# A change to a kernel

A Trainium2 kernel in raw Bass. Each change is traced through the code before it is run; then its result is given, and at the end why.

## The inputs

From the reference program:

~~~python
kernel_name = 'mk_adaln_ffn_d4_seqx_r4_9a1552'
~~~

The reference program's inputs, by name, type and shape:

~~~text
x: float32 [4, 512, 512]
fside_BxSxS_0: float32 [4, 512, 512]
cond_512: float32 [4, 128]
L0_cond_w: float32 [512]
L0_cond_u: float32 [512]
L0_ffn_w_router: float32 [512, 16]
L0_ffn_we1: float32 [16, 512, 256]
L0_ffn_we3: float32 [16, 512, 256]
L0_ffn_we2: float32 [16, 256, 512]
L0_ffn_ws1: float32 [512, 1024]
L0_ffn_ws3: float32 [512, 1024]
L0_ffn_ws2: float32 [1024, 512]
L1_cond_w: float32 [512]
L1_cond_u: float32 [512]
L1_ffn_w_router: float32 [512, 128]
L1_ffn_w_gate: float32 [512, 2048]
L1_ffn_w_up: float32 [512, 2048]
L1_ffn_w_down: float32 [256, 512]
L1_ffn_amplitudes: float32 [128, 8, 2]
L1_ffn_expert_scale: float32 [128]
L1_ffn_shared_w_gate: float32 [512, 512]
L1_ffn_shared_w_up: float32 [512, 512]
L1_ffn_shared_w_down: float32 [512, 512]
L2_cond_w: float32 [512]
L2_cond_u: float32 [512]
L2_ffn_w1: float32 [2048, 512]
L2_ffn_b1: float32 [2048]
L2_ffn_w2: float32 [512, 2048]
L2_ffn_b2: float32 [512]
L3_cond_w: float32 [512]
L3_cond_u: float32 [512]
L3_ffn_w_gate: float32 [2048, 512]
L3_ffn_w_up: float32 [2048, 512]
L3_ffn_w_down: float32 [512, 2048]
~~~

## The kernel

This version passes the check below. Parts that the changes do not touch are left out, as marked.

~~~python
import concourse.bass as bass
from concourse import mybir
F32 = mybir.dt.float32
F32R = mybir.dt.float32r
BF16 = mybir.dt.bfloat16
FP8 = mybir.dt.float8e4
U32 = mybir.dt.uint32
ALU = mybir.AluOpType
ACT = mybir.ActivationFunctionType
AX = mybir.AxisListType
RADD = bass.bass_isa.ReduceOp.add
P = 128
D = 512
C = D // P
NB = 4
S = 512
T = NB * S
Q = S // P
E0, K0 = 16, 4
E1, KB, K1 = 128, 8, 4
HU = 256
# ... lines 22 to 24 left out
BLOCK = 32
MAGIC = 12582912.0
# ... lines 27 to 32 stand in the diff
def alone(engine, passed):
    engine.nop().then_inc(passed, 1)
def adaln_ffn_kernel(nc, A, out):
    place = [16512]
    def sb(name, shape, dt, at=None):
        size = 1
        for k in shape[1:]:
            size *= k
        size *= {F32: 4, F32R: 4, U32: 4, BF16: 2, FP8: 1}[dt]
        size = (size + 31) // 32 * 32
        if at is None:
            at = place[0]
            place[0] += size
        return nc.alloc_sbuf_tensor_at(name, shape, dt, offset=at)
    def sem(name):
        return nc.alloc_semaphore(name)
# ... lines 49 to 54 stand in the diff
    wq_gate = dram("wq_gate", [F, D], BF16)
    wq_up = dram("wq_up", [F, D], BF16)
    wq_down = dram("wq_down", [F, D], BF16)
    wq1 = dram("wq1", [F, D], BF16)
    wq2 = dram("wq2", [F, D], BF16)
    XT = sb("XT", [P, C, T], F32)
    ident = sb("ident", [P, P], F32)
# ... lines 62 to 68 stand in the diff
    wmean = sb("wmean", [P, 2], F32)
    both = place[0]
    Z = [sb("Zh", [P, C, T], F32R), sb("Zl", [P, C, T], F32R)]
    w1_at = place[0] + 2 * 6 * 2 * HU * 4
    W = [[sb(f"W{u}{p}", [P, 6, 2 * HU], F32R) for p in "hl"] for u in range(2)]
# ... lines 74 to 76 left out
    nat = [sb(f"nat{u}", [P, Q, D], F32, at=g_at + u * Q * D * 4) for u in range(2)]
    Ssum = sb("Ssum", [P, 2, T], F32, at=g_at)
# ... lines 79 to 84 left out
    pw = sb("pw", [P, D // BLOCK], F32)
    iv = sb("iv", [P, D // BLOCK], F32)
# ... lines 87 to 104 stand in the diff
        n = 4
        for k in shape[1:]:
            n *= k
        here[0] += (n + 31) // 32 * 32
        return t
    condb = ax("condb", [P, NB * P])
    wv_in = ax("w_in", [P, 4, C])
    uv_in = ax("u_in", [P, 4, C])
    tf = ax("tf", [P, NB])
# ... lines 114 to 119 stand in the diff
    prb = [ax(f"prb{b}", [P, Q, E1 + 4]) for b in range(NB)]
    lg_at = here[0]
    rep = ax("rep", [P, Q, E1 + 4])
    cwt = ax("cwt", [P, Q, P])
    cw0 = ax("cw0", [P, P])
    cwT = ax("cwT", [P, S])
    ckT = ax("ckT", [KB, S])
    here[0] = max(here[0], lg_at + NB * S * 4)
    lgT = [sb(f"lgT{b}", [P, S], F32, at=lg_at + b * S * 4) for b in range(NB)]
    top = ax("top", [P, Q, 8])
    mx = ax("mx", [P, NB, Q])
    sm = ax("sm", [P, Q])
    rs = ax("rs", [P, Q])
    s4 = ax("s4", [P, Q])
    r4 = ax("r4", [P, Q])
    es = ax("es", [P, E1])
    amp = ax("amp", [P, KB, 2])
    mix = ax("mix", [P, KB])
    mixn = ax("mixn", [P, KB])
    mixs = ax("mixs", [P, 2])
# ... lines 140 to 176 left out
    bank = [nc.alloc_psum_tensor(f"bank{i}", [P, 512], F32) for i in range(8)]
    hbk = [[bank[0], bank[1]], [bank[2], bank[3]]]
# ... lines 179 to 181 left out
    s_passed = {e: sem(f"s_passed_{e}") for e in ("dve", "act", "pool", "sp")}
    s_small = sem("s_small")
    s_id = sem("s_id")
    s_tab = sem("s_tab")
# ... lines 186 to 188 left out
    s_fev = sem("s_fev")
    s_xev = sem("s_xev")
    s_fst = [sem("s_fst0"), sem("s_fst1")]
# ... lines 192 to 204 stand in the diff
    s_sgm = sem("s_sgm")
    s_zm = sem("s_zm")
# ... lines 207 to 332 left out
    LAYS = {0: 0, 1: 1, 2: 2, 4: 3, 5: 4, 6: 5}
# ... lines 334 to 359 left out
    def tail_sp(sp):
        sp.wait_ge(s_x, ALLX)
        sp.wait_ge(s_wst, 16 * 80)
        def load_ratio(l, dst, i, done):
            b, q = i // Q, i % Q
            src = ratios[l, b * C:(b + 1) * C, :, q * P:(q + 1) * P].rearrange("c p t -> p c t")
            sp.dma_start(dst[:, :, :], src).then_inc(done, 16)
# ... lines 367 to 374 left out
        for k, (dst, src) in enumerate([(w2T, rows(wq2)), (gT, wq_gate), (uT, wq_up), (dT, rows(wq_down))]):
            sp.dma_start_transpose(dst[:, :, :], src).then_inc(s_wT, 16)
# ... lines 377 to 390 left out
    def tail_dve(v):
        v.wait_ge(s_x, ALLX)
        v.memset(magic[:, :], MAGIC).then_inc(s_mg, 1)
        def body(t, slot, stages):
# ... lines 395 to 404 left out
            def quantise_z():
# ... lines 406 to 412 left out
                v.tensor_scalar(qz[:, :], tq[:, :], MAGIC, 127.0, ALU.subtract, ALU.min).then_inc(s_qz, 1)
# ... lines 414 to 418 left out
            if "B" in stages:
                for k in range(HC):
                    v.wait_ge(s_hp, HC * i + k + 1)
                    hk = hh[:, k * D:(k + 1) * D]
                    v.scalar_tensor_tensor(hk, bh[k % 2][:, :], sb2[:, 4:5], b1b[:, k * D:(k + 1) * D], ALU.mult, ALU.add).then_inc(s_hv, 1)
# ... lines 424 to 431 left out
                v.reciprocal(stB[:, 12:13], stB[:, 5:6]).then_inc(s_hs, 1)
                own_b(v.tensor_scalar(stB[:, 7:8], stB[:, 5:6], wmean[:, 1:2], None, ALU.mult))
            for k in range(HC):
# ... lines 435 to 440 left out
                if "C" in stages and k == 0:
# ... lines 442 to 450 left out
                    v.reciprocal(bz[3][:, :], bz[2][:, :]).then_inc(s_bz, 1)
                if "E" in stages and k == 0:
                    v.wait_ge(s_op3, e + 1)
                    v.tensor_tensor(tile_x(e), chan(bo), tile_x(e), ALU.add).then_inc(s_yo, 1)
# ... lines 455 to 458 left out
                if "B" in stages and k < 2:
# ... lines 460 to 462 left out
                    v.tensor_scalar(qh[:, part], hh[:, part], MAGIC, 127.0, ALU.subtract, ALU.min).then_inc(s_qh, 1)
# ... lines 464 to 467 left out
            if "D" in stages:
# ... lines 469 to 474 left out
                v.reciprocal(bi[3][:, :], bi[2][:, :]).then_inc(s_m3, 1)
# ... lines 476 to 490 left out
            if "B" in stages:
                v.wait_ge(s_op2, i + 1)
                v.scalar_tensor_tensor(tile_x(i), chan(bo), stB[:, 7:8], tile_x(i), ALU.mult, ALU.add).then_inc(s_x2, 1)
        passes(v, body)
    def tail_act(act):
# ... lines 496 to 498 left out
        def begin(n):
# ... lines 500 to 503 left out
            for c4 in range(C):
                last = act.activation(xcol[:, c4, :], XT[:, c4, bass.ds(n * P, P)], ACT.Identity, bias=b2c[:, c4:c4 + 1])
            last.then_inc(s_xc, 1)
        def body(t, slot, stages):
# ... lines 508 to 510 left out
            if "A" in stages:
# ... lines 512 to 515 left out
                act.activation(tile_x(a), chan(bx), ACT.Copy).then_inc(s_xk, 1)
# ... lines 517 to 523 left out
            for k in range(HC):
# ... lines 525 to 528 left out
                if "E" in stages and k in (0, 2):
                    u = k // 2
                    act.wait_ge(s_t8, 2 * e + u + 1)
                    act.activation(ibT[:, u * HT:(u + 1) * HT, :].rearrange("p c t -> p (c t)"), bf(bq), ACT.Copy).then_inc(s_e8, 1)
            if "D" in stages:
                act.activation(warm[:, 1:2], magic[:, 0:1], ACT.Silu)
            for k in range(HC):
# ... lines 536 to 539 left out
                if "B" in stages and k < 2:
                    part = slice(k * HH, (k + 1) * HH)
                    act.wait_ge(s_hs, i + 1)
                    act.activation(hh[:, part], hh[:, part], ACT.Identity, bias=magic[:, 0:1], scale=stB[:, 12:13]).then_inc(s_ht, 1)
            if "A" in stages:
                act.wait_ge(s_t3, a + 1)
                act.activation(qzT[:, :, :].rearrange("p c t -> p (c t)"), bf(bq)[:, 0:D], ACT.Copy).then_inc(s_e3, 1)
            if "C" in stages:
                act.wait_ge(s_t6, c + 1)
                act.activation(mzT[:, :, :].rearrange("p c t -> p (c t)"), bf(bz_t)[:, 0:D], ACT.Copy).then_inc(s_e6, 1)
            if "B" in stages:
                for u in range(2):
                    act.wait_ge(s_t4, 2 * i + u + 1)
                    act.activation(qhT[:, u * HT:(u + 1) * HT, :].rearrange("p c t -> p (c t)"), bf((bq, bz_t)[u]), ACT.Copy).then_inc(s_e4, 1)
            act.activation(warm[:, 0:1], magic[:, 0:1], ACT.Sigmoid)
        passes(act, body)
    def tail_pool(g):
        g.wait_ge(s_x, ALLX)
        half = slice(NI // 2, NI)
        def ratio_mult(n, slot):
            g.wait_ge(s_sg2, n + 1)
            g.wait_ge(s_r2[slot], 8 * (n - slot) + 16)
            g.tensor_tensor(z2T[:, :, :], z2T[:, :, :], r2[slot][:, :, :], ALU.mult).then_inc(s_z2, 1)
# ... lines 563 to 584 left out
    def tail_pe(pe):
# ... lines 586 to 590 left out
        def body(t, slot, stages):
# ... lines 592 to 599 left out
            for k in range(HC):
# ... lines 601 to 615 left out
                if "C" in stages and k == 1:
# ... lines 617 to 620 left out
                    pe.wait_ge(s_r3[1 - slot], 8 * (c - (1 - slot)) + 16)
                    turn(lambda n: r3[1 - slot][:, n, :], C, bx, ident, s_t5)
            if "E" in stages:
                pe.wait_ge(s_wT, 16 * 5)
                pe.wait_ge(s_x2, min(t, NT) if isinstance(t, int) else t)
# ... lines 626 to 668 left out
    def _(sp):
        vec = lambda name: A[name].rearrange("(c p) -> p c", p=P)
        with nc.allow_non_contiguous_dma("channel tables, once"):
            sp.dma_start(condb[:, :], A["cond_512"].rearrange("(o b) k -> o (b k)", o=1).to_broadcast([P, NB * P])).then_inc(s_small, 16)
# ... lines 673 to 675 left out
        def portion(parts, r, q, slot):
            at_least(sp, s_wlo, q - 1)
            if not isinstance(q, int):
                alone(sp, s_passed["sp"])
            for where, src in parts[r]:
                dst = raw[slot][:, where:where + 1, :] if isinstance(where, int) else raw[slot][:, :, where]
                sp.dma_start(dst, src).then_inc(s_raw[slot], 16)
# ... lines 683 to 687 left out
        def load_batch(b):
            for kind in range(2):
                at_least(sp, s_tr, 8 * (b - 1) + 4 * (kind + 1))
                sp.dma_start(nat[kind][:, :, :], src_of[kind][b].rearrange("(q p) d -> p q d", p=P)).then_inc(s_nat[kind], 16)
        load_batch(0)
        unit(shared0_pool(0), 0, 0, 2)
        load_batch(1)
# ... lines 695 to 701 stand in the diff
                portion(w_parts(shared0_pool(0)), 2, 2, 0)
        for u in range(1, 3):
# ... lines 704 to 711 stand in the diff
            pick = lambda w: w[bass.ds(e, 1)].rearrange("o d h -> (o d) h")
            return (pick(A["L0_ffn_we1"]), pick(A["L0_ffn_we3"]), pick(A["L0_ffn_we2"]))
        def store_cw(b):
            sp.wait_ge(s_rev[2], b + 1)
            for q in range(Q):
                sp.dma_start(cw_rows[:, b * S + q * P:b * S + (q + 1) * P], cwT[32 * q:32 * q + E0, 0:P]).then_inc(s_cst, 16)
# ... lines 718 to 726 left out
        def along(j, s8):
            first = sum(len(ALONG[s]) for s in range(s8))
            for k, (kind, name, a) in enumerate(ALONG[s8]):
# ... lines 730 to 732 left out
                alone(sp, s_passed["sp"])
                at_least(sp, s_ab, N_AB * j + idx - n_mx)
                alone(sp, s_passed["sp"])
                sp.dma_start(wt[:, :], w_rows[name].rearrange("(i p) f -> i p f", p=P)[bass.ds(2 * j + a, 1)].rearrange("o p f -> (o p) f")).then_inc(s_wt, 16)
                if kind == "mx":
                    sp.wait_ge(s_wq, N_MX * j + n_mx + 1)
                    alone(sp, s_passed["sp"])
                    sp.dma_start(w_to[name].rearrange("(i p) f -> i p f", p=P)[bass.ds(2 * j + a, 1)].rearrange("o p f -> (o p) f"), wo[:, :]).then_inc(s_wst, 16)
        def cw_load(rows, row, tt, n, slot):
            sp.wait_ge(s_g, 2 * n - 2 * CW_SLOTS + 2)
            alone(sp, s_passed["sp"])
            src = rows[bass.ds(row, 1), tt * S:(tt + 1) * S].to_broadcast([P, S])
            sp.dma_start(cwb[slot][:, :], src).then_inc(s_cwb[slot], 16)
        def ahead_cw(rows, n0, j, s8, last):
            m8 = s8 + 1
            if m8 < 8 or not last:
                cw_load(rows, 2 * (j + m8 // 8) + m8 % 8 // 4, m8 % 4, n0 + 8 * j + m8, m8 % CW_SLOTS)
        portion(w_parts(expert_pool(1)), 0, 15, 1)
        cw_load(cw_rows, 0, 0, 16, 0)
        def expert_pair(j, last):
# ... lines 753 to 760 stand in the diff
                    portion(w_parts(pool), tt, 15 + 6 * nj + 3 * par + tt, (15 + 3 * par + tt) % 2)
                ahead_cw(cw_rows, 16, j, s8, last)
                if s8 - 1 in LAYS:
                    k = LAYS[s8 - 1]
                    sp.wait_ge(s_rat, NB * C + 6 * j + k + 1)
                    sp.dma_start(ratios[k % 3, bass.ds(2 * j + k // 3, 1)].rearrange("o p f -> (o p) f"), ro[k % 2][:, :]).then_inc(s_rst[k % 2], 16)
                along(j, s8)
        expert_pair(0, False)
        with sp.Fori(1, E0 // 2 - 1) as j:
            expert_pair(j, False)
        expert_pair(E0 // 2 - 1, True)
        sp.wait_ge(s_rst[0], 16 * 24)
        sp.wait_ge(s_rst[1], 16 * 24)
        def load_ratios1(lo, hi):
            for i in range(lo, hi):
                if i >= 2:
                    sp.wait_ge(s_zm, NB * C + i - 1)
                sp.dma_start(ro[i % 2][:, :], ratios[0, i]).then_inc(s_rld[i % 2], 16)
# ... lines 779 to 787 left out
        sp.wait_ge(s_kt[0], 16 * 8)
        sp.dma_start(rw_raw[:, :, :], A["L1_ffn_w_router"].rearrange("(c p) e -> p c e", p=P)).then_inc(s_rwl, 16)
        sp.dma_start(es[:, :], A["L1_ffn_expert_scale"].rearrange("(o e) -> o e", o=1).to_broadcast([P, E1])).then_inc(s_rwl, 16)
# ... lines 791 to 801 left out
        def base_pair(j, last, name, first):
            for s8 in range(8):
                ahead_cw(ck_rows, NK, j, s8, last)
                nj, npar, ntt = j + (s8 + 1) // 8, (s8 + 1) % 8 // 4, (s8 + 1) % 4
                if ntt < 2 and not (last and s8 in (3, 4, 7)):
                    q = PQK + 4 * nj + 2 * npar + 2 + ntt
                    portion(w_parts(base_pool(2 * nj + npar + 1)), ntt, q, ntt % 2)
                elif last and s8 == 4:
# ... lines 810 to 813 left out
                view = lambda w: w.rearrange("(i p) f -> i p f", p=P)[bass.ds(8 * (j - first) + s8, 1)].rearrange("o p f -> (o p) f")
                sp.wait_ge(s_wq, 48 + 8 * j + s8)
                alone(sp, s_passed["sp"])
                sp.dma_start(wt[:, :], view(w_rows[name])).then_inc(s_wt, 16)
                sp.wait_ge(s_wq, 48 + 8 * j + s8 + 1)
                alone(sp, s_passed["sp"])
# ... lines 820 to 823 left out
        sp.wait_ge(s_wst, 16 * (48 + 8 * (HALF_PAIRS + 1)))
        sp.dma_start_transpose(w1T[:, :, :], wq1).then_inc(s_wT, 16)
# ... lines 826 to 856 stand in the diff
        v.tensor_reduce(tf[:, :], condb[:, :].rearrange("p (b k) -> p b k", k=P), AX.X, ALU.add).then_inc(s_tab, 1)
        v.wait_ge(s_taba, 3)
        v.tensor_scalar(hb_[:, :], tf[:, :], 0.5, 0.5, ALU.mult, ALU.add).then_inc(s_tab, 1)
        v.tensor_scalar(cb4[:, :], tf[:, :], 0.2, 0.8, ALU.mult, ALU.add).then_inc(s_tab, 1)
        v.wait_ge(s_tab, 3)
# ... lines 862 to 894 stand in the diff
            if ready is not None:
                v.wait_ge(s_scw, ready)
                v.tensor_tensor(sg[m][:, :], sg[m][:, :], hbk[m][1][:, :], ALU.mult).then_inc(s_g, 1)
            else:
                v.wait_ge(s_silu, 2 * n + m + 1)
                v.scalar_tensor_tensor(sg[m][:, :], sg[m][:, :], scale, hbk[m][1][:, :], ALU.mult, ALU.mult).then_inc(s_g, 1)
        def add_out(n, tt):
            for d in range(C):
                v.wait_ge(s_o, 4 * n + d + 1)
                xt = XT[:, d, tt * S:(tt + 1) * S]
                v.tensor_tensor(xt, xt, obk[d][:, :], ALU.add).then_inc(s_x, 1)
        def step(n, tt, scale, cnt=None, out=True):
            for m in range(2):
                gate(n, m, scale, None if cnt is None else 2 * cnt + m + 1)
            if out:
                add_out(n - 1, (tt - 1) % 4)
        def shared_units(u0, nu, scale, first, more=None):
            for u in range(nu):
                for tt in range(4):
                    step(4 * (u0 + u) + tt, tt, scale, out=not (first and u == 0 and tt == 0))
# ... lines 915 to 921 left out
        def router(layer, E):
# ... lines 923 to 932 left out
            v.tensor_tensor(RW[1][:, :, 0:E], rw_raw[:, :, 0:E], RW[0][:, :, 0:E].bitcast(F32), ALU.subtract).then_inc(s_rw, 1)
# ... lines 934 to 940 left out
            for b in range(NB):
# ... lines 942 to 945 left out
                v.tensor_tensor(prb[b][:, :, 0:E], lg, mx[:, b, :].rearrange("p (q o) -> p q o", o=1).to_broadcast([P, Q, E]), ALU.subtract).then_inc(s_lgs, 1)
                mine(v.memset(prb[b][:, :, E:E + 4], -5.0))
        def choose(layer, E, b):
# ... lines 949 to 964 left out
            mine(v.tensor_reduce(s4[:, :], cw, AX.X, ALU.add))
            if layer:
                mine(v.tensor_scalar(s4[:, :], s4[:, :], 1e-8, None, ALU.add))
            mine(v.reciprocal(r4[:, :], s4[:, :]))
            if layer:
                mine(v.tensor_tensor(cw, cw, wide(r4), ALU.mult))
                v.tensor_tensor(cw, cw, es[:, :].rearrange("p (o e) -> p o e", o=1).to_broadcast([P, Q, E]), ALU.mult).then_inc(s_cwd, 1)
# ... lines 972 to 975 left out
        sh = 1.0 / (K0 + 1.0)
        shared_units(0, 2, sh, True)
# ... lines 978 to 985 stand in the diff
            def own(ins):
                k[0] += 1
# ... lines 988 to 990 left out
            wide = lambda t: t[:, :].rearrange("p (n o) -> p n o", o=1).to_broadcast([P, D // BLOCK, BLOCK])
# ... lines 992 to 994 left out
            own(v.reciprocal(iv[:, :], sc[:, :]))
# ... lines 996 to 999 left out
            own(v.tensor_tensor(wv[:, :], wv[:, :], wt[:, :], ALU.add))
            own(v.tensor_tensor(wv[:, :], wv[:, :], wt[:, :], ALU.subtract))
            at_least(v, s_wst, 16 * mxn)
            v.tensor_tensor(blocks(wo), blocks(wv), wide(sc), ALU.mult).then_inc(s_wq, 1)
        def expert_pair(j):
            for s8 in range(8):
                par, tt = s8 // 4, s8 % 4
                n = 16 + 8 * j + s8
                cnt = 8 * j + s8
                gate(n, 0, None, 2 * cnt + 1)
# ... lines 1010 to 1027 stand in the diff
                    if kind == "mx":
                        n_mx = sum(x[0] == "mx" for x in ALONG_FLAT[:first + k])
                        mx_tile(10 * j + first + k, N_MX * j + n_mx)
        expert_pair(0)
        with v.Fori(1, E0 // 2) as j:
# ... lines 1033 to 1035 left out
        v.tensor_reduce(absall[:, :], abssum[:, :, :], AX.X, ALU.add).then_inc(s_ws, 1)
# ... lines 1037 to 1039 left out
        v.reciprocal(wscale[:, :], wmean[:, :]).then_inc(s_ws, 1)
        v.wait_ge(s_ws, 3)
        def z_batch(b):
            for i in range(b * C, (b + 1) * C):
                v.wait_ge(s_rld[i % 2], 16 * (i // 2 + 1))
                v.wait_ge(s_zs, i + 1)
                z = zs[i % C][:, :]
                v.tensor_tensor(z, z, ro[i % 2][:, :], ALU.mult).then_inc(s_zm, 1)
# ... lines 1048 to 1055 left out
        def base_pair(j, which):
            for s8 in range(8):
# ... lines 1058 to 1060 left out
                for m in range(2):
# ... lines 1062 to 1064 left out
                    v.tensor_tensor(st, st, sg[m][:, :], ALU.add).then_inc(s_sadd, 1)
                v.wait_ge(s_wt, 16 * (80 + 8 * j + s8 + 1))
                base = MXD * 48 + 2 * (8 * j + s8)
                v.tensor_scalar(wt[:, :], wt[:, :], wscale[:, which:which + 1], 1.0, ALU.mult, ALU.min).then_inc(s_wd, 1)
                v.wait_ge(s_wd, base + 1)
                v.tensor_scalar(wt[:, :], wt[:, :], -1.0, MAGIC, ALU.max, ALU.add).then_inc(s_wd, 1)
                v.wait_ge(s_wd, base + 2)
                v.wait_ge(s_wst, 16 * (48 + 8 * j + s8))
                v.tensor_scalar(wo[:, :], wt[:, :], MAGIC, None, ALU.subtract).then_inc(s_wq, 1)
# ... lines 1074 to 1077 left out
        for tt in range(4):
            for d in range(C):
                v.wait_ge(s_o, 4 * (NOUT + tt) + d + 1)
                xt = XT[:, d, tt * S:(tt + 1) * S]
                v.tensor_tensor(xt, xt, obk[d][:, :], ALU.add).then_inc(s_x, 1)
        tail_dve(v)
    @block.scalar
    def _(a):
        a.wait_ge(s_tab, 1)
        a.wait_ge(s_small, 16 * 9)
        a.activation(tf[:, :], tf[:, :], ACT.Sigmoid).then_inc(s_taba, 1)
# ... lines 1089 to 1095 stand in the diff
                at_least(a, sem_, val)
            a.activation(W[par][0][:, rows:rows + 2, :], raw[slot][:, :, :], ACT.Copy).then_inc(s_whi, 1)
        def z_hi(zi, par, dst):
            a.wait_ge(s_zm, zi + 1)
            a.activation(dst, sg[par][:, :], ACT.Copy).then_inc(s_zh, 1)
        def zt(t, c, b):
            return t[:, c, bass.ds(b * S, S)]
# ... lines 1103 to 1123 stand in the diff
                    a.wait_ge(s_z, i - 1)
                a.wait_ge(s_xev, i + 1)
                alone(a, s_passed["act"])
                a.activation(sg[c % 2][:, :], zt(XT, c, b), ACT.Sigmoid).then_inc(s_sgm, 1)
                if not (isinstance(i, int) and i == 0):
# ... lines 1129 to 1133 left out
            split_hi(r, 0, r, 0, 2 * r, [])
        with a.Fori(1, NB - 1) as b:
# ... lines 1136 to 1141 stand in the diff
            a.wait_ge(s_h, 2 * n + m + 1)
            at_least(a, *sg_free)
            a.activation(sg[m][:, :], hbk[m][0][:, :], ACT.Silu).then_inc(s_silu, 1)
            if g_par is not None:
                a.wait_ge(s_g, 2 * n + m + 1)
                at_least(a, s_o, 4 * n - 4)
                a.activation(G[g_par][0][:, m, :], sg[m][:, :], ACT.Copy).then_inc(s_gh, 1)
        def portion(U, par, r, q, half_, free_n=None):
            free = [(s_h, 8 * (U - 1))] if r < 2 else [(s_o, 16 * (U - 1))]
            split_hi(q, half_, (q if isinstance(q, int) else free_n) % 2, par, 2 * r, free)
# ... lines 1152 to 1154 left out
        def router(layer, E):
# ... lines 1156 to 1158 left out
            for b in range(NB):
                a.wait_ge(s_rp[0], NB * layer + b + 1)
                a.activation(lgT[b][:, :], hbk[b // 2][b % 2][:, :], ACT.Copy).then_inc(s_rev[0], 1)
            for b in range(NB):
                a.wait_ge(s_lgs, NB * layer + b + 1)
                a.activation(prb[b][:, :, 0:E], prb[b][:, :, 0:E], ACT.Exp).then_inc(s_pex, 1)
        def chosen_out(layer, b):
            a.wait_ge(s_rp[2], NB * layer + b + 1)
            if layer:
                a.activation(cwT[:, :], obk[3][:, :], ACT.Copy).then_inc(s_rev[2], 1)
            else:
                at_least(a, s_cst, 16 * Q * b)
                a.activation(cwT[:, 0:P], obk[3][:, 0:P], ACT.Copy).then_inc(s_rev[2], 1)
        def mixed_out(b):
# ... lines 1173 to 1175 left out
            a.activation(ckT[:, :], obk[2 if b < NB - 1 else 1][0:KB, :], ACT.Copy).then_inc(s_rev[3], 1)
# ... lines 1177 to 1193 left out
                        else:
                            portion(u + 1, (u + 1) % 2, tt, q, q // 2)
# ... lines 1196 to 1218 stand in the diff
                        a.wait_ge(s_wt, 16 * (10 * j + first + k + 1))
                        col = abssum[:, 0 if name == "w1" else 1, bass.ds(2 * j + t, 1)]
                        alone(a, s_passed["act"])
                        a.activation(wt[:, :], wt[:, :], ACT.Abs, accum_out=col).then_inc(s_ab, 1)
        expert_pair(0)
        with a.Fori(1, E0 // 2) as j:
            expert_pair(j)
        def z_batch(b):
            a.wait_ge(s_x, 4 * (N0 - NB + b + 1))
            for c in range(C):
# ... lines 1229 to 1235 stand in the diff
                a.wait_ge(s_zm, NB * C + b * C + c + 1)
                a.activation(zt(Z[0], c, b), zs[c][:, :], ACT.Copy).then_inc(s_zh, 1)
# ... lines 1238 to 1244 left out
        def base_pair(j, last):
            for s8 in range(8):
                par, tt = s8 // 4, s8 % 4
                n = NK + 8 * j + s8
                for m in range(2):
                    cnt = 2 * (8 * j + s8) + m + 1 - 2
                    free = (s_sadd, cnt) if not (isinstance(cnt, int) and cnt <= 0) else (s_gl, 2 * NOUT)
                    if not isinstance(cnt, int) and s8 == 0:
                        a.wait_ge(s_gl, 2 * NOUT)
                    half(n, m, free)
                if tt < 2 and not (last and par == 1):
# ... lines 1256 to 1263 left out
        for tt in range(4):
# ... lines 1265 to 1268 left out
            a.activation(W[1][0][:, 2 * (tt % 2):2 * (tt % 2) + 2, :], Ssum[:, :, tt * S:(tt + 1) * S], ACT.Copy).then_inc(s_sh, 1)
        tail_act(a)
    @block.gpsimd
    def _(g):
        g.memset(ident[:, :], 0.0).then_inc(s_id, 1)
        g.memset(identb[:, :], 0.0).then_inc(s_id, 1)
        g.wait_ge(s_id, 2)
# ... lines 1276 to 1292 stand in the diff
        def zt(t, c, b):
            return t[:, c, bass.ds(b * S, S)]
# ... lines 1295 to 1304 stand in the diff
        def split_lo(q, slot, par, rows):
# ... lines 1306 to 1312 stand in the diff
        with g.Fori(1, NB - 1) as b:
            setup_batch(b, False)
# ... lines 1315 to 1317 left out
        def lo(n, m, par):
            g.wait_ge(s_gh, 2 * n + m + 1)
            g.tensor_tensor(G[par][1][:, m, :], sg[m][:, :], G[par][0][:, m, :].bitcast(F32), ALU.subtract).then_inc(s_gl, 1)
        def weigh(n, m, slot, half_):
            g.wait_ge(s_silu, 2 * n + m + 1)
            g.wait_ge(s_cwb[slot], 16 * (half_ + 1))
            g.tensor_tensor(sg[m][:, :], sg[m][:, :], cwb[slot][:, :], ALU.mult).then_inc(s_scw, 1)
# ... lines 1325 to 1335 left out
        def expert_pair(j):
            for s8 in range(8):
                par, tt = s8 // 4, s8 % 4
# ... lines 1339 to 1353 stand in the diff
        g.wait_ge(s_ws, 1)
        g.partition_all_reduce(absall[:, :], absall[:, :], P, RADD).then_inc(s_wsg, 1)
        def z_batch(b):
            for c in range(C):
                g.wait_ge(s_zh, NB * C + b * C + c + 1)
                g.tensor_tensor(zt(Z[1], c, b), zs[c][:, :], zt(Z[0], c, b).bitcast(F32), ALU.subtract).then_inc(s_z, 1)
# ... lines 1360 to 1362 left out
        def base_pair(j, last):
            for s8 in range(8):
# ... lines 1365 to 1368 left out
                if tt < 2 and not (last and par == 1):
# ... lines 1370 to 1376 left out
        for tt in range(4):
            g.wait_ge(s_sh, tt + 1)
            r = 2 * (tt % 2)
            g.tensor_tensor(W[1][1][:, r:r + 2, :], Ssum[:, :, tt * S:(tt + 1) * S],
                            W[1][0][:, r:r + 2, :].bitcast(F32), ALU.subtract).then_inc(s_sl, 1)
# ... lines 1382 to 1384 left out
    def _(pe):
        pe.wait_ge(s_id, 4)
        def setup_batch(b):
            for kind in range(2):
                pe.wait_ge(s_nat[kind], 16 * (b + 1))
                for c in range(C):
                    at_least(pe, (s_fev, s_xev)[kind], 4 * (b - 1) + c + 1 if isinstance(b, int) else 4 * b - 3 + c)
                    dst = (hbk[c // 2][c % 2], obk[c])[kind]
# ... lines 1393 to 1398 left out
        def hidden(n, par, tt, q=None, z=None):
# ... lines 1400 to 1404 left out
            for m in range(2):
                at_least(pe, s_g, 2 * n + m - 1)
                for k in range(2):
                    last = None
                    for c in range(C):
                        for w, act in PASSES:
                            last = pe.matmul(hbk[m][k][:, :], W[par][w][:, c, k * HU + m * P:k * HU + (m + 1) * P],
                                             Z[act][:, c, tt * S:(tt + 1) * S], start=(c == 0 and (w, act) == PASSES[0]),
                                             stop=(c == C - 1 and (w, act) == PASSES[-1]))
                last.then_inc(s_h, 1)
# ... lines 1415 to 1462 left out
        def mix_chosen(b, dst):
            pe.wait_ge(s_rev[2], NB + b + 1)
            pe.wait_ge(s_mix, 1)
            pe.matmul(dst[0:KB, :], mixn[:, :], cwT[:, :], start=True, stop=True).then_inc(s_rp[3], 1)
# ... lines 1467 to 1475 left out
        pe.wait_ge(s_fev, NB * C)
# ... lines 1477 to 1530 left out
~~~

## The check

Each version is built for the chip and then run in the instruction-level simulator with its race detector on. The run must end, and the outputs must be finite and agree with the reference within bounds. A version can fail by a data race, a semaphore race, a deadlock, NaN or inf, wrong values, a read of memory that it has not written, or a refusal by the build. The simulator fills memory that was never written with NaN and refuses most reads of bytes that still belong to an earlier tile.

## Change 1, to the kernel above

~~~diff
--- before.py
+++ after.py
@@ -27,6 +27,7 @@
 EXPONENT = 0x7F800000
 TINY = 2.0 ** -120
 CW_SLOTS = 2
+E30 = 10686474581524.463
 def at_least(engine, sem, value):
     if not (isinstance(value, int) and value <= 0):
         engine.wait_ge(sem, value)
@@ -49,6 +50,8 @@
     def dram(name, shape, dt):
         return nc.dram_tensor(name, shape, dt).ap()
     ft = dram("ft", [C * NB, P, S], F32)
+    fek = dram("fek", [C * NB, P, S], F32)
+    fekv = dram("fekv", [C * NB, P, S], F32)
     ratios = dram("ratios", [3, C * NB, P, S], F32)
     cw_rows = dram("cw_rows", [E0, T], F32)
     ck_rows = dram("ck_rows", [KB, T], F32)
@@ -62,7 +65,8 @@
     identb = sb("identb", [P, P], BF16)
     dec = sb("dec", [P, 4, NB * C], F32)
     ub = sb("ub", [P, 4, NB * C], F32)
-    ncb = sb("ncb", [P, NB * C], F32)
+    nncb = sb("nncb", [P, NB * C], F32)
+    dcs = sb("dcs", [P, 4, NB * C], F32)
     abssum = sb("abssum", [P, 2, NB * C], F32)
     absall = sb("absall", [P, 2], F32)
     wscale = sb("wscale", [P, 2], F32)
@@ -87,18 +91,19 @@
     sc = sb("sc", [P, D // BLOCK], F32)
     aux = place[0]
     kt = [sb(f"kt{u}", [P, S], F32) for u in range(2)]
-    uk = sb("uk", [P, S], F32)
+    an = sb("an", [P, S], F32)
     ek = sb("ek", [P, S], F32)
     ekv = sb("ekv", [P, S], F32)
     euk = sb("euk", [P, S], F32)
-    eukv = sb("eukv", [P, S], F32)
+    num = sb("num", [P, S], F32)
     nf = sb("nf", [P, S], F32)
     df = sb("df", [P, S], F32)
-    back = sb("back", [P, S + 8], F32)
+    ad = sb("ad", [P, S], F32)
     ro = [sb(f"ro{u}", [P, S], F32) for u in range(2)]
     eks = [ek, sb("ek2", [P, S], F32, at=w1_at)]
     ekvs = [ekv, sb("ekv2", [P, S], F32, at=w1_at + S * 4)]
-    zs = [uk, ek, ekv, euk]
+    inv0 = sb("inv0", [P, S], F32, at=w1_at + 2 * S * 4)
+    zs = [an, ek, ekv, euk]
     here = [aux]
     def ax(name, shape, dt=F32):
         t = sb(name, shape, dt, at=here[0])
@@ -114,6 +119,7 @@
     hb_ = ax("hb_", [P, NB])
     cb4 = ax("cb4", [P, NB])
     ew = ax("ew", [P, 4, C])
+    dpl = ax("dpl", [P, 4, NB * C])
     here[0] = aux
     rw_raw = ax("rw_raw", [P, C, P])
     RW = [ax("RWh", [P, C, P], F32R), ax("RWl", [P, C, P], F32R)]
@@ -192,13 +198,19 @@
     s_kt = [sem("s_kt0"), sem("s_kt1")]
     s_kc = sem("s_kc")
     s_ek = sem("s_ek")
-    s_ekv = sem("s_ekv")
-    s_uk = sem("s_uk")
     s_euk = sem("s_euk")
-    s_gm = sem("s_gm")
-    s_lay = sem("s_lay")
-    s_nd = sem("s_nd")
-    s_dd = sem("s_dd")
+    s_kek = sem("s_kek")
+    s_fw = sem("s_fw")
+    s_sc = sem("s_sc")
+    s_bw = sem("s_bw")
+    s_diag = sem("s_diag")
+    s_num = sem("s_num")
+    s_dsum = sem("s_dsum")
+    s_den = sem("s_den")
+    s_lninv = sem("s_lninv")
+    s_inv0 = sem("s_inv0")
+    s_prod = sem("s_prod")
+    s_inv = sem("s_inv")
     s_rat = sem("s_rat")
     s_rst = [sem("s_rst0"), sem("s_rst1")]
     s_rld = [sem("s_rld0"), sem("s_rld1")]
@@ -695,7 +707,10 @@
         for b in range(NB):
             for i in range(C * b, C * (b + 1)):
                 sp.wait_ge(s_fev, i + 1)
+                sp.wait_ge(s_kc, i + 1)
                 sp.dma_start(ft[i], kt[i % 2][:, :]).then_inc(s_fst[i % 2], 16)
+                sp.dma_start(fek[i], eks[i % 2][:, :]).then_inc(s_fst[i % 2], 16)
+                sp.dma_start(fekv[i], ekvs[i % 2][:, :]).then_inc(s_fst[i % 2], 16)
             if b + 2 < NB:
                 load_batch(b + 2)
             if b == 1:
@@ -704,8 +719,8 @@
             unit(shared0_pool(u), 3 * u, u % 2)
         sp.wait_ge(s_rat, NB * C)
         sp.wait_ge(s_z, NB * C)
-        sp.wait_ge(s_fst[0], 16 * 8)
-        sp.wait_ge(s_fst[1], 16 * 8)
+        sp.wait_ge(s_fst[0], 48 * 8)
+        sp.wait_ge(s_fst[1], 48 * 8)
         sp.dma_start(rw_raw[:, :, 0:E0], A["L0_ffn_w_router"].rearrange("(c p) e -> p c e", p=P)).then_inc(s_rwl, 16)
         unit(shared0_pool(3), 9, 1, 2)
         def expert_pool(e):
@@ -753,8 +768,13 @@
             for s8 in range(8):
                 if s8 in (0, 4):
                     a = s8 // 4
-                    at_least(sp, s_gm, 13 + 6 * j + 3 * a)
-                    sp.dma_start(kt[a][:, :], ft[bass.ds(2 * j + a, 1)].rearrange("o p f -> (o p) f")).then_inc(s_kt[a], 16)
+                    row = lambda t: t[bass.ds(2 * j + a, 1)].rearrange("o p f -> (o p) f")
+                    at_least(sp, s_diag, 13 + 6 * j + 3 * a)
+                    sp.dma_start(kt[a][:, :], row(ft)).then_inc(s_kt[a], 16)
+                    at_least(sp, s_fw, 32 + 12 * j + 6 * a)
+                    alone(sp, s_passed["sp"])
+                    sp.dma_start(ek[:, :], row(fek)).then_inc(s_kek, 16)
+                    sp.dma_start(ekv[:, :], row(fekv)).then_inc(s_kek, 16)
                 nj, par, tt = j + (s8 + 1) // 8, (s8 + 1) % 8 // 4, (s8 + 1) % 4
                 if tt < 3 and not (last and s8 == 7):
                     pool = shared1_pool(0) if last and par == 1 else expert_pool(2 * nj + par + 1)
@@ -826,31 +846,36 @@
         sp.dma_start(b1b[:, :], A["L2_ffn_b1"].rearrange("(o f) -> o f", o=1).to_broadcast([P, F])).then_inc(s_tb, 16)
         base_pair(HALF_PAIRS + 1, True, "w2", HALF_PAIRS)
         tail_sp(sp)
-    def lay_dve(v, s, p, l, i, buf, ek, ekv):
-        one = lambda t: t[:, l, bass.ds(i, 1)]
-        v.wait_ge(s_ek, p + 1)
-        at_least(v, s_euk, s)
-        v.tensor_scalar(uk[:, :], buf[:, :], one(ub), 30.0, ALU.add, ALU.min).then_inc(s_uk, 1)
-        v.wait_ge(s_ekv, p + 1)
-        at_least(v, s_nd, 2 * s)
-        keep = one(dec).to_broadcast([P, S])
-        v.tensor_tensor_scan(nf[:, :], keep, ekv[:, :], 0.0, ALU.mult, ALU.add)
-        v.tensor_tensor_scan(back[:, S - 1::-1], keep, ekv[:, S - 1::-1], 0.0, ALU.mult, ALU.add).then_inc(s_lay, 1)
-        v.wait_ge(s_lay, 4 * s + 1)
-        v.scalar_tensor_tensor(nf[:, :], back[:, 1:S + 1], one(dec), nf[:, :], ALU.mult, ALU.add).then_inc(s_lay, 1)
-        v.tensor_tensor_scan(df[:, :], keep, ek[:, :], 0.0, ALU.mult, ALU.add)
-        v.wait_ge(s_lay, 4 * s + 2)
-        v.tensor_tensor_scan(back[:, S - 1::-1], keep, ek[:, S - 1::-1], 0.0, ALU.mult, ALU.add).then_inc(s_lay, 1)
-        v.wait_ge(s_lay, 4 * s + 3)
-        v.scalar_tensor_tensor(df[:, :], back[:, 1:S + 1], one(dec), df[:, :], ALU.mult, ALU.add).then_inc(s_lay, 1)
-    def ratio_dve(v, s, i, dst):
-        v.wait_ge(s_nd, 2 * s + 2)
+    def lay_forward(v, l, i, ek, ekv, which):
+        keep = dec[:, l, bass.ds(i, 1)].to_broadcast([P, S])
+        if which == 0:
+            v.tensor_tensor_scan(nf[:, :], keep, ekv[:, :], 0.0, ALU.mult, ALU.add).then_inc(s_fw, 1)
+        else:
+            v.tensor_tensor_scan(df[:, :], keep, ek[:, :], 0.0, ALU.mult, ALU.add).then_inc(s_fw, 1)
+    def lay_diagonal(v, s, buf):
         v.wait_ge(s_euk, s + 1)
-        v.tensor_scalar(euk[:, :], euk[:, :], 1e-8, None, ALU.max).then_inc(s_dd, 1)
-        v.wait_ge(s_dd, 2 * s + 1)
-        v.reciprocal(uk[:, :], euk[:, :]).then_inc(s_dd, 1)
-        v.wait_ge(s_dd, 2 * s + 2)
-        v.scalar_tensor_tensor(dst, eukv[:, :], ncb[:, bass.ds(i, 1)], uk[:, :], ALU.mult, ALU.mult).then_inc(s_rat, 1)
+        v.scalar_tensor_tensor(num[:, :], euk[:, :], E30, buf[:, :], ALU.min, ALU.mult).then_inc(s_diag, 1)
+    def lay_backward(v, s, l, i, which):
+        keep = dec[:, l, bass.ds(i, 1)].to_broadcast([P, S - 1])
+        v.wait_ge(s_sc, 2 * s + which + 1)
+        t, scaled = ((nf, an), (df, ad))[which]
+        v.tensor_tensor_scan(t[:, S - 2::-1], keep, scaled[:, S - 2::-1], t[:, S - 1:S], ALU.mult, ALU.add).then_inc(s_bw, 1)
+    def lay_sums(v, s):
+        v.wait_ge(s_bw, 2 * s + 1)
+        v.wait_ge(s_diag, s + 1)
+        v.tensor_tensor(num[:, :], nf[:, :], num[:, :], ALU.add).then_inc(s_num, 1)
+        v.wait_ge(s_bw, 2 * s + 2)
+        v.scalar_tensor_tensor(euk[:, :], euk[:, :], E30, df[:, :], ALU.min, ALU.add).then_inc(s_dsum, 1)
+        v.wait_ge(s_dsum, s + 1)
+        v.tensor_scalar(euk[:, :], euk[:, :], 1e-8, None, ALU.max).then_inc(s_den, 1)
+    def ratio_dve(v, s, i, inv, dst):
+        v.wait_ge(s_inv0, s + 1)
+        v.tensor_tensor(euk[:, :], euk[:, :], inv[:, :], ALU.mult).then_inc(s_prod, 1)
+        v.wait_ge(s_prod, s + 1)
+        v.scalar_tensor_tensor(inv[:, :], euk[:, :], 2.0, inv[:, :], ALU.subtract, ALU.mult).then_inc(s_inv, 1)
+        v.wait_ge(s_inv, s + 1)
+        v.wait_ge(s_num, s + 1)
+        v.scalar_tensor_tensor(dst, num[:, :], nncb[:, bass.ds(i, 1)], inv[:, :], ALU.mult, ALU.mult).then_inc(s_rat, 1)
     @block.vector
     def _(v):
         v.wait_ge(s_small, 16 * 9)
@@ -862,33 +887,44 @@
         for b in range(NB):
             v.tensor_scalar(dec[:, :, b * C:(b + 1) * C], ew[:, :, :], hb_[:, b:b + 1], None, ALU.mult)
             v.tensor_copy(ub[:, :, b * C:(b + 1) * C], uv_in[:, :, :])
-            v.tensor_copy(ncb[:, b * C:(b + 1) * C], cb4[:, b:b + 1].to_broadcast([P, C])).then_inc(s_tab, 1)
+            v.tensor_scalar(nncb[:, b * C:(b + 1) * C], cb4[:, b:b + 1].to_broadcast([P, C]), -1.0, None, ALU.mult).then_inc(s_tab, 1)
         v.wait_ge(s_tab, 3 + NB)
-        v.memset(back[:, S:S + 8], 0.0).then_inc(s_tab, 1)
+        v.tensor_scalar(dcs[:, :, :], dec[:, :, :], -1.0, 1.0, ALU.mult, ALU.add)
+        v.tensor_scalar(dpl[:, :, :], dec[:, :, :], 1.0, None, ALU.add).then_inc(s_tab, 1)
         v.wait_ge(s_tab, 4 + NB)
+        v.tensor_tensor(dcs[:, :, :], dcs[:, :, :], dpl[:, :, :], ALU.mult).then_inc(s_tab, 1)
+        v.wait_ge(s_tab, 5 + NB)
         def z_mul(zi, par, src):
             v.wait_ge(s_sgm, zi + 1)
             v.tensor_tensor(sg[par][:, :], sg[par][:, :], src, ALU.mult).then_inc(s_zm, 1)
         def clamp(i, slot):
             v.wait_ge(s_fev, i + 1)
-            v.tensor_scalar(eks[slot][:, :], kt[slot][:, :], 30.0, None, ALU.min).then_inc(s_kc, 1)
+            v.wait_ge(s_ek, i + 1)
+            v.scalar_tensor_tensor(ekvs[slot][:, :], eks[slot][:, :], E30, kt[slot][:, :], ALU.min, ALU.mult)
+            v.tensor_scalar(eks[slot][:, :], eks[slot][:, :], E30, None, ALU.min).then_inc(s_kc, 1)
         def setup_batch(b, last):
             for c in range(C):
                 i = C * b + c
+                v.wait_ge(s_kc, i + 1)
+                lay_forward(v, 0, i, eks[c % 2], ekvs[c % 2], 0)
+                lay_forward(v, 0, i, eks[c % 2], ekvs[c % 2], 1)
+                if not (isinstance(i, int) and i == 0):
+                    ratio_dve(v, i - 1, i - 1, inv0, ro[(c + 1) % 2][:, :])
+                    v.wait_ge(s_rat, i)
+                    z_mul(i - 1, (c + 1) % 2, ro[(c + 1) % 2][:, :])
+                lay_diagonal(v, i, kt[c % 2])
+                lay_backward(v, i, 0, i, 0)
                 if not (last and c == C - 1):
                     clamp(i + 1, (c + 1) % 2)
-                if not (isinstance(i, int) and i == 0):
-                    ratio_dve(v, i - 1, i - 1, ro[(c + 1) % 2][:, :])
-                    v.wait_ge(s_rat, i)
-                    z_mul(i - 1, (c + 1) % 2, ro[(c + 1) % 2][:, :])
-                lay_dve(v, i, i, 0, i, kt[c % 2], eks[c % 2], ekvs[c % 2])
+                lay_backward(v, i, 0, i, 1)
+                lay_sums(v, i)
         clamp(0, 0)
         setup_batch(0, False)
         with v.Fori(1, NB - 1) as b:
             setup_batch(b, False)
         setup_batch(NB - 1, True)
         n = NB * C
-        ratio_dve(v, n - 1, n - 1, ro[1][:, :])
+        ratio_dve(v, n - 1, n - 1, inv0, ro[1][:, :])
         v.wait_ge(s_rat, n)
         z_mul(n - 1, 1, ro[1][:, :])
         def gate(n, m, scale, ready):
@@ -978,8 +1014,6 @@
         router(0, E0)
         shared_units(2, 2, sh, False, lambda k: choose(0, E0, k) if k < NB else None)
         v.wait_ge(s_cst, 16 * NB * Q)
-        v.memset(back[:, S:S + 8], 0.0).then_inc(s_tab, 1)
-        v.wait_ge(s_tab, 5 + NB)
         def mx_tile(w, mxn):
             v.wait_ge(s_wt, 16 * (w + 1))
             k = [0]
@@ -1010,18 +1044,20 @@
                 if s8 - 1 in LAYS:
                     k = LAYS[s8 - 1]
                     at_least(v, s_rst[k % 2], 16 * (3 * j + k // 2))
-                    ratio_dve(v, 16 + 6 * j + k, 2 * j + k // 3, ro[k % 2][:, :])
-                if s8 in (0, 4):
-                    a = s8 // 4
-                    v.wait_ge(s_kt[a], 16 * (j + 1))
-                    v.wait_ge(s_rat, 16 + 6 * j + 3 * a)
-                    v.tensor_scalar(uk[:, :], kt[a][:, :], 30.0, None, ALU.min).then_inc(s_kc, 1)
+                    ratio_dve(v, 16 + 6 * j + k, 2 * j + k // 3, ad, ro[k % 2][:, :])
                 gate(n, 1, None, 2 * cnt + 2)
                 if s8 in LAYS:
                     k = LAYS[s8]
-                    if k % 3:
-                        v.wait_ge(s_rat, 16 + 6 * j + k)
-                    lay_dve(v, 16 + 6 * j + k, 16 + 2 * j + k // 3, 1 + k % 3, 2 * j + k // 3, kt[k // 3], ek, ekv)
+                    s, l, i = 16 + 6 * j + k, 1 + k % 3, 2 * j + k // 3
+                    v.wait_ge(s_kt[k // 3], 16 * (j + 1))
+                    v.wait_ge(s_kek, 32 * i + 32)
+                    v.wait_ge(s_rat, s)
+                    lay_forward(v, l, i, ek, ekv, 0)
+                    lay_forward(v, l, i, ek, ekv, 1)
+                    lay_diagonal(v, s, kt[k // 3])
+                    lay_backward(v, s, l, i, 0)
+                    lay_backward(v, s, l, i, 1)
+                    lay_sums(v, s)
                 add_out(n - 1, (tt - 1) % 4)
                 first = sum(len(ALONG[s]) for s in range(s8))
                 for k, (kind, _name, _a) in enumerate(ALONG[s8]):
@@ -1089,7 +1125,7 @@
         a.activation(ew[:, :, :], wv_in[:, :, :], ACT.Exp).then_inc(s_taba, 1)
         a.wait_ge(s_taba, 2)
         a.activation(ew[:, :, :], ew[:, :, :], ACT.Exp, scale=-1.0).then_inc(s_taba, 1)
-        a.wait_ge(s_tab, 4 + NB)
+        a.wait_ge(s_tab, 5 + NB)
         def split_hi(q, half, slot, par, rows, free):
             a.wait_ge(s_raw[slot], 32 * (half + 1))
             for sem_, val in free:
@@ -1103,21 +1139,37 @@
         def begin(b, c):
             i = C * b + c
             a.wait_ge(s_tr, 8 * b + c + 1)
-            at_least(a, s_fst[c % 2], 16 * (2 * b + c // 2))
+            at_least(a, s_fst[c % 2], 48 * (2 * b + c // 2))
             if not (isinstance(i, int) and i < 2):
-                a.wait_ge(s_gm, i - 1)
+                a.wait_ge(s_diag, i - 1)
+            a.activation(eks[c % 2][:, :], hbk[c // 2][c % 2][:, :], ACT.Exp).then_inc(s_ek, 1)
             a.activation(kt[c % 2][:, :], hbk[c // 2][c % 2][:, :], ACT.Copy).then_inc(s_fev, 1)
-            a.wait_ge(s_kc, i + 1)
-            a.activation(eks[c % 2][:, :], eks[c % 2][:, :], ACT.Exp).then_inc(s_ek, 1)
+        def scale(s, l, i, which):
+            a.wait_ge(s_fw, 2 * s + which + 1)
+            alone(a, s_passed["act"])
+            a.activation((an, ad)[which][:, :], (nf, df)[which][:, :], ACT.Copy, scale=dcs[:, l, bass.ds(i, 1)]).then_inc(s_sc, 1)
+        def diagonal(s, l, i, buf):
+            at_least(a, s_inv, s)
+            alone(a, s_passed["act"])
+            a.activation(euk[:, :], buf[:, :], ACT.Exp, bias=ub[:, l, bass.ds(i, 1)]).then_inc(s_euk, 1)
+        def guess(s, inv):
+            a.wait_ge(s_den, s + 1)
+            a.activation(inv[:, :], euk[:, :], ACT.Ln).then_inc(s_lninv, 1)
+            a.wait_ge(s_lninv, s + 1)
+            a.activation(inv[:, :], inv[:, :], ACT.Exp, scale=-1.0).then_inc(s_inv0, 1)
         def setup_batch(b, last):
             for c in range(C):
                 i = C * b + c
+                if not (isinstance(i, int) and i == 0):
+                    guess(i - 1, inv0)
+                scale(i, 0, i, 0)
+                scale(i, 0, i, 1)
+                a.wait_ge(s_fev, i + 1)
+                diagonal(i, 0, i, kt[c % 2])
                 if c < C - 1:
                     begin(b, c + 1)
                 elif not last:
                     begin(b + 1, 0)
-                a.wait_ge(s_uk, i + 1)
-                a.activation(euk[:, :], uk[:, :], ACT.Exp).then_inc(s_euk, 1)
                 a.wait_ge(s_tr, 8 * b + 4 + c + 1)
                 a.activation(zt(XT, c, b), obk[c][:, :], ACT.Copy).then_inc(s_xev, 1)
                 if not (isinstance(i, int) and i < 2):
@@ -1136,6 +1188,7 @@
             setup_batch(b, False)
         split_hi(2, 1, 0, 0, 4, [])
         setup_batch(NB - 1, True)
+        guess(NB * C - 1, inv0)
         z_hi(NB * C - 1, 1, zt(Z[0], C - 1, NB - 1))
         a.wait_ge(s_z, NB * C)
         def half(n, m, sg_free, g_par=None):
@@ -1196,23 +1249,23 @@
         shared_units(0, 2)
         router(0, E0)
         shared_units(2, 2, lambda k: more_out(0, k))
-        def lay_act(s):
-            a.wait_ge(s_uk, s + 1)
-            a.activation(euk[:, :], uk[:, :], ACT.Exp).then_inc(s_euk, 1)
         def expert_pair(j):
             for s8 in range(8):
                 par, tt = s8 // 4, s8 % 4
                 n = 16 + 8 * j + s8
                 half(n, 0, (s_gl, 2 * n - 1), s8 % 2)
-                if s8 in (0, 4):
-                    a.wait_ge(s_kc, 16 + 2 * j + s8 // 4 + 1)
-                    a.activation(ek[:, :], uk[:, :], ACT.Exp).then_inc(s_ek, 1)
                 half(n, 1, (s_gl, 2 * n), s8 % 2)
                 if tt < 3:
                     loc = 15 + 3 * par + tt
                     portion(5 + 2 * j + par, (5 + par) % 2, tt, 6 * j + loc, 3 * j + loc // 2, loc)
                 if s8 in LAYS:
-                    lay_act(16 + 6 * j + LAYS[s8])
+                    k = LAYS[s8]
+                    s, l, i = 16 + 6 * j + k, 1 + k % 3, 2 * j + k // 3
+                    a.wait_ge(s_kt[k // 3], 16 * (j + 1))
+                    diagonal(s, l, i, kt[k // 3])
+                    scale(s, l, i, 0)
+                    scale(s, l, i, 1)
+                    guess(s, ad)
                 first = sum(len(ALONG[s]) for s in range(s8))
                 for k, (kind, name, t) in enumerate(ALONG[s8]):
                     if kind == "abs":
@@ -1229,7 +1282,6 @@
                 i = b * C + c
                 if b == 0:
                     a.wait_ge(s_rat, NB * C + 6 * E0 // 2)
-                    a.wait_ge(s_nd, 2 * (NB * C + 6 * E0 // 2))
                 at_least(a, s_z, NB * C + i - 3 if b else 0)
                 a.activation(zs[c][:, :], zt(XT, c, b), ACT.Sigmoid).then_inc(s_zs, 1)
             for c in range(C):
@@ -1276,17 +1328,6 @@
         for t in (ident, identb):
             g.affine_select(out=t[:, :], in_=t[:, :], compare_op=ALU.not_equal, fill=1.0, base=0,
                             pattern=[[-1, P]], channel_multiplier=1).then_inc(s_id, 1)
-        def ekv_of(p, buf, ek, ekv):
-            g.wait_ge(s_ek, p + 1)
-            g.tensor_tensor(ekv[:, :], ek[:, :], buf[:, :], ALU.mult).then_inc(s_ekv, 1)
-        def lay(s, buf):
-            g.wait_ge(s_euk, s + 1)
-            g.tensor_tensor(eukv[:, :], euk[:, :], buf[:, :], ALU.mult).then_inc(s_gm, 1)
-            g.wait_ge(s_lay, 4 * s + 2)
-            g.wait_ge(s_gm, s + 1)
-            g.tensor_tensor(eukv[:, :], nf[:, :], eukv[:, :], ALU.add).then_inc(s_nd, 1)
-            g.wait_ge(s_lay, 4 * s + 4)
-            g.tensor_tensor(euk[:, :], df[:, :], euk[:, :], ALU.add).then_inc(s_nd, 1)
         def z_lo(zi, par, dst, hi):
             g.wait_ge(s_zh, zi + 1)
             g.tensor_tensor(dst, sg[par][:, :], hi, ALU.subtract).then_inc(s_z, 1)
@@ -1295,10 +1336,6 @@
         def setup_batch(b, last):
             for c in range(C):
                 i = C * b + c
-                lay(i, kt[c % 2])
-                if not (last and c == C - 1):
-                    n = (c + 1) % 2
-                    ekv_of(i + 1, kt[n], eks[n], ekvs[n])
                 if not (isinstance(i, int) and i == 0):
                     cz, bz_ = ((c - 1), b) if c else (C - 1, b - 1)
                     z_lo(i - 1, (c + 1) % 2, zt(Z[1], cz, bz_), zt(Z[0], cz, bz_).bitcast(F32))
@@ -1306,7 +1343,6 @@
             g.wait_ge(s_whi, q + 1)
             g.tensor_tensor(W[par][1][:, rows:rows + 2, :], raw[slot][:, :, :],
                             W[par][0][:, rows:rows + 2, :].bitcast(F32), ALU.subtract).then_inc(s_wlo, 1)
-        ekv_of(0, kt[0], eks[0], ekvs[0])
         setup_batch(0, False)
         for r in range(2):
             split_lo(r, r, 0, 2 * r)
@@ -1339,15 +1375,11 @@
                 n = 16 + 8 * j + s8
                 weigh(n, 0, s8 % 2, 4 * j + s8 // 2)
                 lo(n, 0, s8 % 2)
-                if s8 in (0, 4):
-                    ekv_of(16 + 2 * j + s8 // 4, kt[s8 // 4], ek, ekv)
                 weigh(n, 1, s8 % 2, 4 * j + s8 // 2)
                 lo(n, 1, s8 % 2)
                 if tt < 3:
                     loc = 15 + 3 * par + tt
                     split_lo(6 * j + loc, loc % 2, (5 + par) % 2, 2 * tt)
-                if s8 in LAYS:
-                    lay(16 + 6 * j + LAYS[s8], kt[LAYS[s8] // 3])
         expert_pair(0)
         with g.Fori(1, E0 // 2) as j:
             expert_pair(j)
~~~

### Trace

1. The diff, hunk by hunk:
   - `E30` is added, and DRAM `fek`, `fekv`.
   - `ncb` becomes `nncb`, and `dcs` is added.
   - `uk`, `eukv`, `back` become `an`, `num`, `ad`. `inv0` goes at `w1_at + 2*S*4`, and `dpl` into the table scratch.
   - Semaphores are replaced.
   - SP stores three tiles per item on `s_fst` (48 per item) and later loads `ek`, `ekv` on `s_kek`.
   - DVE is split into `lay_forward`, `lay_diagonal`, `lay_backward`, `lay_sums` and a new `ratio_dve`.
   - Table setup raises `s_tab` to 5+NB.
   - Clamping moves after the exponential.
   - ACT gains `scale`, `diagonal`, `guess`. Pool loses `ekv_of` and `lay`.

2. Is the new arithmetic equal? With F the forward scan and T the two-sided sum, T_t = F_t + d(x_{t+1}+B_{t+1}) and T_{t+1} = dF_t + x_{t+1} + B_{t+1}, so T_t = dT_{t+1} + (1-d²)F_t. `dcs` is (1-d)(1+d). The reverse scan covers columns 510 to 0 (511 elements, matching `S - 1`) and starts from column 511, where T = F. The reciprocal step gives (d·inv-2)·inv = -inv', and `nncb` is -cb4; the signs cancel. exp(30) is 1.0686e13, so clamping after exp matches. Values agree.

3. Table setup: `s_tab` reaches 3, then 3+NB, then 4+NB after `dpl`, and 5+NB after the product. ACT waits for 5+NB before overwriting the scratch. `dpl` lies in kt1's bytes, and kt1 is written only after that wait. Closed.

4. Setup trip i=0: ACT `scale(0)` waits `s_fw` 1 and 2. DVE issues both forwards once `s_kc` is 1, from `clamp(0, 0)`, fed by ACT's `begin` for item 0. `diagonal` needs `s_fev` 1. DVE `lay_diagonal` waits `s_euk` 1, and the backward scans wait `s_sc` 1 and 2. Trip i=1: ACT `guess(0)` waits `s_den` 1, given by `lay_sums(0)`. DVE ratio(0) waits `s_inv0` 1, and `diagonal(1)` waits `s_inv` 1. Trip 15 is the same with 15 and 16. No cycle.

5. Overwrites in setup. ACT writes `an` after `s_fw` 2i+1, which DVE raises after its own `s_bw` waits for the previous item. `nf` is rewritten by the backward scan only after `s_sc`. `num` is rewritten after `s_rat` i. `inv0` is rewritten after `s_den`, later than `s_rat` of the item before. In `clamp`, the product reads `eks` and the next DVE instruction writes it: a read followed by a write on one in-order queue, with no data flowing between them. The Trainium skill warns of same-engine read-after-write, which this is not. No fault established.

6. Expert pair j. `s_fw` before the load is 32 + 12j + 6a: each item 2j+a has three layers of two forwards, so j=0 gives 32 and 38, and j=7 gives 116 and 122. `s_kek` is 32(i+1) with i=2j+a, and the next load waits for all six forwards, so no partial sum can satisfy it. `s_diag` 13+6j+3a: for j=1, a=0 it is 19, the count after the third layer on kt0. At j=0 it is 13, but SP has already passed `s_rat` 16. SP's wait at s8=4 needs forwards at s8=2, and SP already waited for that layer's ratio at s8=3. No deadlock there.

7. Reused bytes at expert start. From aux, `ek` and `ekv` occupy 6144 to 10240, over prb[0] and part of prb[1]. `store_cw` waits `s_rev[2]`, which follows the choosing work. `ad` at 18432 to 20480 overlaps `cwt`, `cw0` and `cwT`. ACT writes it after `s_fw`, which DVE raises after `s_cst` 16*NB*Q. In later use, `ad` holds the inverse, and DVE waits `s_rat` s before the next forwards. `z_batch` reuses `an`, `ek`, `ekv`, `euk` after `s_rat` 64, when every lay is done. Closed.

8. The new stores: `sp.dma_start(fek[i], eks[i % 2]...)` and `sp.dma_start(fekv[i], ekvs[i % 2]...)`. For odd i the sources are `ek2` at `w1_at` and `ekv2` at `w1_at + 2048`. In the old code no DMA read them. Item i's overwrite is covered by `at_least(a, s_fst[c % 2], 48 * (2 * b + c // 2))`: for i=3, 48, the full count of item 1. For i=15 it is 48·7=336, items 1 to 13. The store of item 15 itself brings 384.

9. Who waits for 384 before those bytes change? They are also the start of W[1] high: a row is 512·4 = 2048 bytes, so rows 0:2 are exactly `ek2` and `ekv2`. ACT writes them in `portion(u + 1, (u + 1) % 2, tt, q, q // 2)` with u=0, r=0, q=3: `a.activation(W[par][0][:, rows:rows + 2, :], raw[slot]...)`. Its waits are `s_raw[slot]` and the free list `(s_h, 8*(U-1))`, which is 0 and vanishes. Before it ACT passed `s_z` 16, which follows ratio, z_mul, z_hi and z_lo. None of these involves the store's completion.

10. Could SP's order close it? SP issues the item-15 stores, then `for u in range(1, 3): unit(...)`, and only afterwards `sp.wait_ge(s_fst[1], 48 * 8)`. The raw load of q=3 therefore precedes the completion wait. Its `s_raw` completion says nothing about the earlier stores: the Trainium skill's DMA page states that completion is not FIFO per issuing engine, and the full semaphore count is the only proof. The printed ACT and Pool lines have no other `s_fst` wait. Left-out ACT lines near `shared_units` are unchanged, and the old program had no need of one for these bytes.

11. `inv0` at rows 2:3 of the same W[1]: its last read is ratio(15), before `s_rat` 16, `s_zm`, `s_z` 16. ACT waits `s_z` 16 before writing weights. That overlap closes; only the stores of `ek2` and `ekv2` stay open.

12. Operand legality: ACT Copy with a [P,1] scale, DVE in SBUF, DMA between SBUF and DRAM. Pool loses work and touches no PSUM. Growth is under 1 KiB.

13. Values and waits forecast a run that ends with right numbers. The remaining exposure is the DMA read of `ek2`/`ekv2` for item 15 against ACT's first W[1] write, unordered by any printed semaphore. The time gap is comfortable, but a detector that follows ordering would report it. A data race is the forecast.

Verdict before the run: it fails with a data race (chance of passing: 32 in 100).

### Result

The version produced NaN or inf.

~~~text
NonfiniteError: dt.float32@kt0_86_set:[[512, 128], [1, 512]]_acted has 4104 nonfinite elements, 6.26220703125%
~~~

## Trying a fix

The message counts 4104 of 128·512 elements nonfinite and names `kt0`; `_acted` likely means the activation of that operand. `diagonal` is the Exp that reads `kt0`, in `a.activation(euk[:, :], buf[:, :], ACT.Exp, bias=ub[...])`. Fp32 exp overflows above about 88.7. 4104 is 8·512 + 8, which fits eight channels with a large `u` plus a borderline one. Change 1 removed the earlier minimum with 30 and clamps with `E30` only after inf exists, which is too late for the check. The sum must be bounded first, so DVE writes it to `euk` and ACT exponentiates in place. `begin` has the same slip on the bank and gets the same order. Step 9's open stores of `ek2` and `ekv2` get an ACT wait for 48·8.

~~~diff
--- before.py
+++ after.py
@@ -201,4 +201,6 @@
     s_euk = sem("s_euk")
     s_kek = sem("s_kek")
+    s_kmin = sem("s_kmin")
+    s_uk = sem("s_uk")
     s_fw = sem("s_fw")
     s_sc = sem("s_sc")
@@ -853,5 +855,7 @@
         else:
             v.tensor_tensor_scan(df[:, :], keep, ek[:, :], 0.0, ALU.mult, ALU.add).then_inc(s_fw, 1)
-    def lay_diagonal(v, s, buf):
+    def lay_diagonal(v, s, l, i, buf):
+        at_least(v, s_inv, s)
+        v.tensor_scalar(euk[:, :], buf[:, :], ub[:, l, bass.ds(i, 1)], 30.0, ALU.add, ALU.min).then_inc(s_uk, 1)
         v.wait_ge(s_euk, s + 1)
         v.scalar_tensor_tensor(num[:, :], euk[:, :], E30, buf[:, :], ALU.min, ALU.mult).then_inc(s_diag, 1)
@@ -900,7 +904,7 @@
         def clamp(i, slot):
             v.wait_ge(s_fev, i + 1)
+            v.tensor_scalar(eks[slot][:, :], kt[slot][:, :], 30.0, None, ALU.min).then_inc(s_kmin, 1)
             v.wait_ge(s_ek, i + 1)
-            v.scalar_tensor_tensor(ekvs[slot][:, :], eks[slot][:, :], E30, kt[slot][:, :], ALU.min, ALU.mult)
-            v.tensor_scalar(eks[slot][:, :], eks[slot][:, :], E30, None, ALU.min).then_inc(s_kc, 1)
+            v.tensor_tensor(ekvs[slot][:, :], eks[slot][:, :], kt[slot][:, :], ALU.mult).then_inc(s_kc, 1)
         def setup_batch(b, last):
             for c in range(C):
@@ -913,5 +917,5 @@
                     v.wait_ge(s_rat, i)
                     z_mul(i - 1, (c + 1) % 2, ro[(c + 1) % 2][:, :])
-                lay_diagonal(v, i, kt[c % 2])
+                lay_diagonal(v, i, 0, i, kt[c % 2])
                 lay_backward(v, i, 0, i, 0)
                 if not (last and c == C - 1):
@@ -1055,5 +1059,5 @@
                     lay_forward(v, l, i, ek, ekv, 0)
                     lay_forward(v, l, i, ek, ekv, 1)
-                    lay_diagonal(v, s, kt[k // 3])
+                    lay_diagonal(v, s, l, i, kt[k // 3])
                     lay_backward(v, s, l, i, 0)
                     lay_backward(v, s, l, i, 1)
@@ -1143,6 +1147,7 @@
             if not (isinstance(i, int) and i < 2):
                 a.wait_ge(s_diag, i - 1)
-            a.activation(eks[c % 2][:, :], hbk[c // 2][c % 2][:, :], ACT.Exp).then_inc(s_ek, 1)
             a.activation(kt[c % 2][:, :], hbk[c // 2][c % 2][:, :], ACT.Copy).then_inc(s_fev, 1)
+            a.wait_ge(s_kmin, i + 1)
+            a.activation(eks[c % 2][:, :], eks[c % 2][:, :], ACT.Exp).then_inc(s_ek, 1)
         def scale(s, l, i, which):
             a.wait_ge(s_fw, 2 * s + which + 1)
@@ -1150,7 +1155,7 @@
             a.activation((an, ad)[which][:, :], (nf, df)[which][:, :], ACT.Copy, scale=dcs[:, l, bass.ds(i, 1)]).then_inc(s_sc, 1)
         def diagonal(s, l, i, buf):
-            at_least(a, s_inv, s)
+            a.wait_ge(s_uk, s + 1)
             alone(a, s_passed["act"])
-            a.activation(euk[:, :], buf[:, :], ACT.Exp, bias=ub[:, l, bass.ds(i, 1)]).then_inc(s_euk, 1)
+            a.activation(euk[:, :], euk[:, :], ACT.Exp).then_inc(s_euk, 1)
         def guess(s, inv):
             a.wait_ge(s_den, s + 1)
@@ -1191,4 +1196,5 @@
         guess(NB * C - 1, inv0)
         z_hi(NB * C - 1, 1, zt(Z[0], C - 1, NB - 1))
+        a.wait_ge(s_fst[1], 48 * 8)
         a.wait_ge(s_z, NB * C)
         def half(n, m, sg_free, g_par=None):
~~~

Neither exponential, of k or of k + u, then sees more than 30, so neither overflows. DVE writes `euk` for item s after `s_inv` s, behind the last reads of item s-1, and ACT waits `s_uk` s+1. `clamp` raises `s_kmin` before it waits `s_ek`, so both handshakes end. The `s_fst[1]` wait orders the last odd stores before W[1]. The risks are a hidden race in the unprinted lines or the expert-start overlaps, and accuracy of the Newton-refined inverse. A pass is likelier than not. Chance of passing: 77 in 100.

The patched version passed the check.

The run confirms that bounding the sum before the Exp cures the fault for the check; the patched version was not run on a chip. The `s_kmin` handshake and the `s_fst[1]` wait add more order than that needs, and no run tested either alone. `begin` and `diagonal` again wait on DVE for a clamp before the exponential, so the part of the change that clamped k and k + u after it is given up. The `E30` minimums on `euk` are now needless and could go.

## Why change 1 failed

The rule that decides the case is the check's own: outputs must be finite, and the message shows that it was applied to an activation's intermediate result. Before the change, `tensor_scalar(uk[:, :], buf[:, :], one(ub), 30.0, ALU.add, ALU.min)` protected the Exp of k + u.

By the code, every reader of the raw `euk` takes `ALU.min` with `E30` first, so inf would become `E30`. The Trainium skill's page on ScalarE gives +Inf for exp of +Inf. A chip is therefore likely unharmed; not run.

On a chip. Only the checker objects to this; by the code and the pages no harm to the result on a chip follows (not run).

The trace in hindsight. Step 2 went wrong: "exp(30) is 1.0686e13, so clamping after exp matches. Values agree." It compared only final values and assumed a finite intermediate. The removed minimum with 30.0 beside the new `ACT.Exp, bias=ub[...]` showed that the bound before the exponential was gone. Step 4 visited `diagonal` for semaphores only, and step 13's forecast of "a run that ends with right numbers" fell with step 2.

Steps 8 to 10 named a second possible fault: the item-15 stores of `ek2` and `ekv2` against ACT's first `W[1]` write. No run reported it. Step 10 goes too far in "Its `s_raw` completion says nothing about the earlier stores": within one queue of one DMA engine, a later packet's write comes after an earlier packet's read, so the load's completion does cover the stores' reads in each ring that it shares with them. Nothing is ordered across engines. The failing run ended on the nonfinite value, and the patched version passed with a wait added at that place. The forecast of a data race is therefore not borne out, and the pass does not show that the wait was needed. The semaphore counts, offsets and overlaps in steps 6 to 9 recount correctly.

To carry over. When a clamp moves from before an Exp to after it, check the range of the unclamped argument, bias included, because this check rejects an inf intermediate even where a later `min` would hide it.
